# A change to a kernel

A Trainium2 kernel in Tile. Each change is traced through the code before it is run; then its result is given, and at the end why.

## The inputs

From the reference program:

~~~python
kernel_name = 'mk_pixart_seq_d1_seqx_r4_8f379d'
~~~

The reference program's inputs, by name, type and shape:

~~~text
x: float32 [8, 512, 256]
cond_1024: float32 [8, 256]
ctx_1024: float32 [8, 64, 256]
L0_xcond_ln_gamma: float32 [256]
L0_xcond_ln_beta: float32 [256]
L0_xcond_Wq: float32 [256, 256]
L0_xcond_Wk: float32 [256, 256]
L0_xcond_Wv: float32 [256, 256]
L0_xcond_router_W: float32 [768, 3]
L0_xcond_router_b: float32 [3]
L0_xcond_e_w1: float32 [3, 768, 512]
L0_xcond_e_b1: float32 [3, 512]
L0_xcond_e_w2: float32 [3, 512, 256]
L0_xcond_e_b2: float32 [3, 256]
L0_xcond_gate_w1: float32 [768, 256]
L0_xcond_gate_b1: float32 [256]
L0_xcond_gate_w2: float32 [256, 256]
L0_xcond_gate_b2: float32 [256]
L0_xcond_out_w: float32 [256, 256]
L0_xcond_out_b: float32 [256]
~~~

## The kernel

This version passes the check below. Parts that the changes do not touch are left out, as marked.

~~~python
from contextlib import ExitStack
import concourse.bass as bass
import concourse.tile as tile
from concourse import mybir
from concourse.masks import make_identity
from concourse._compat import with_exitstack
F32 = mybir.dt.float32
AF = mybir.ActivationFunctionType
ALU = mybir.AluOpType
AX = mybir.AxisListType
PSUM = bass.MemoryType.PSUM
@with_exitstack
# ... lines 13 to 36 left out
):
    nc = tc.nc
    P = 128
    B, T, H = x.shape
    CT = context.shape[1]
    E, C3, RH = e_w1.shape
    KH = H // P
    NT = T // P
    RC = RH // P
    NE = E * RC
    NCH = NE + H // P
    G0 = E * RH
    R0 = G0 + H
    ED = E - 1
    NP = B // 2
    LN_EPS = 1e-5
    SCALE = float(H) ** -0.5
    const = ctx.enter_context(tc.tile_pool(name="const", bufs=1))
    dram = ctx.enter_context(tc.tile_pool(name="dram", bufs=2, space=bass.MemoryType.DRAM))
    setup = ctx.enter_context(tc.tile_pool(name="setup", bufs=2))
    xpool = ctx.enter_context(tc.tile_pool(name="xpool", bufs=2))
    npool = ctx.enter_context(tc.tile_pool(name="npool", bufs=2))
    work = ctx.enter_context(tc.tile_pool(name="work", bufs=2))
# ... lines 60 to 73 left out
    def h_tile(i, name):
        return hpool.tile([P, E, RC, T], F32, tag=f"h{i}", name=name)
    ident = const.tile([P, P], F32, tag="ident", name="ident")
    eps_t = const.tile([P, 1], F32, tag="eps_t", name="eps_t")
    warm_t = const.tile([P, 1], F32, tag="warm_t", name="warm_t")
    behind_t = const.tile([P, 1], F32, tag="behind_t", name="behind_t")
# ... lines 80 to 84 left out
    TB = 32
    NH = T // 2
    NJ = NH // TB
# ... lines 88 to 102 left out
    def load_x_blocks(b):
        S["xb", b] = xpool.tile([P, KH, T], F32, tag="xb", name=f"xb_{b}")
# ... lines 105 to 139 left out
    NR = NE + 5 * KH + E * KH
    late_rows = []
    r = 0
    for src, n in (
# ... lines 144 to 152 left out
    ):
        if src.shape[0] == B or NE < r < NE + 3 * KH:
            late_rows.append((rows[r : r + n, :], src))
        else:
            nc.gpsimd.dma_start(rows[r : r + n, :], src)
# ... lines 158 to 162 left out
    rb_c = const.tile([ED, 2], F32, tag="rb_c", name="rb_c")
# ... lines 164 to 166 left out
    rwd = const.tile([P, 3 * KH, ED], F32, tag="rwd", name="rwd")
    w1 = const.tile([P, 2 * KH, R0 + ED], F32, tag="w1", name="w1")
    ws = const.tile([P, 3, R0 // (2 * P), P], F32, tag="ws", name="ws")
    S1, S2, S4 = range(3)
    def load_first(g, part):
        src, n = (e_w1[g], RH) if g < E else (gate_w1, H)
        lo = part * KH
        for k in range(KH) if g in (1, 2) and not part else (slice(0, KH),):
            nc.sync.dma_start(
                w1[:, lo : lo + KH, g * RH : g * RH + n][:, k],
                rows_of(src[part * H : (part + 1) * H, :])[:, k],
            )
    def load_anchor(g):
        src = e_w1[g] if g < E else gate_w1
        nc.sync.dma_start(wa[g], rows_of(src[anchor, :]))
    def combine(a, sums, add):
        (a11, a12), (a21, a22) = a
        s1, s2, s4 = sums
# ... lines 185 to 188 left out
    def combine_gate():
        combine(
            [[gw2_sb[:, k, i * P : (i + 1) * P] for k in range(2)] for i in range(2)],
            [gw2s[:, s, :] for s in (S1, S2, S4)],
            nc.gpsimd.tensor_tensor,
        )
    def combine_weights(g):
        n = RH if g < E else H
        qs = slice(g * RH // (2 * P), (g * RH + n) // (2 * P))
        a = w1[:, :KH, g * RH : g * RH + n].rearrange("p k (q i c) -> p k q i c", i=2, c=P)
        combine(
            [[a[:, k, :, i, :] for k in range(2)] for i in range(2)],
            [ws[:, s, qs, :] for s in (S1, S2, S4)],
            nc.gpsimd.tensor_tensor,
        )
    cols = const.tile([P, NR], F32, tag="cols", name="cols")
    b1_c = cols[:, :NCH]
    gamma_c = cols[:, NCH : NCH + KH]
    beta_c = cols[:, NCH + KH : NCH + 2 * KH]
    gb2_c = cols[:, NCH + 2 * KH : NCH + 3 * KH]
    ob_c = cols[:, NCH + 3 * KH : NCH + 4 * KH]
    b2_c = cols[:, NCH + 4 * KH :].rearrange("p (e k) -> p e k", k=KH)
    QB = 32
    condT = const.tile([P, KH, QB], F32, tag="condT", name="condT")
    nc.gpsimd.memset(condT, 0.0)
    vT = const.tile([P, KH, B * CT], F32, tag="vT", name="vT")
    mr = const.tile([P, KH, B, CT], F32, tag="mr", name="mr")
# ... lines 216 to 218 left out
    nc.gpsimd.tensor_copy(w1[:, KH:, R0:], rwd[:, KH : 2 * KH, :])
    for m in range(KH):
        nc.gpsimd.tensor_copy(mr[:, m, :, 0], rwd[:, m, 0:1].to_broadcast([P, B]))
# ... lines 222 to 224 left out
    gg = const.tile([P, H], F32, tag="gg", name="gg")
# ... lines 226 to 232 left out
    def small_transposes():
        pt = bank(2, "pt_rows")
        nc.tensor.transpose(pt[:, :P], rows, ident)
        nc.vector.tensor_copy(cols, pt[:, :NR])
# ... lines 237 to 251 left out
    def transpose_weights(dst, w_sb, i, name):
# ... lines 253 to 258 left out
        nc.scalar.copy(dst.rearrange("p k n -> p (k n)"), pt)
# ... lines 260 to 290 left out
    def keep_keys(m):
        first = m0[:, m * B : (m + 1) * B]
        nc.vector.tensor_tensor(
            mr[:, m, :, 1:], ps_m[m][:, :, 1:], first.unsqueeze(2).to_broadcast([P, B, CT - 1]), ALU.subtract
        )
    rbias = const.tile([P, NP, ED], F32, tag="rbias", name="rbias")
# ... lines 297 to 299 left out
    def router_anchor():
# ... lines 301 to 310 left out
        dst = rrow.rearrange("e (i j) -> e j i", i=2)
        src = ps[:ED, :B].rearrange("e (j i) -> e j i", i=2)
        nc.scalar.activation(dst, src, AF.Identity, bias=rb_c[:, 0:1])
# ... lines 314 to 330 left out
    def store_router_rows(j):
        S["vrd", j] = dram.tile([2, ED, CT], F32, tag="vrd", name=f"vrd_{j}")
        for i in range(2):
            (nc.sync if j else nc.gpsimd).dma_start(
                S["vrd", j][i].rearrange("e c -> c e"), S["vw", j][row_half(i), R0:]
            )
    def spread_router_rows(j):
        vrd = S.pop(("vrd", j))
        S["vr", j] = work.tile([P, ED, 2, TB], F32, tag="vr", name=f"vr_{j}", bufs=1)
# ... lines 340 to 344 left out
    abias = const.tile([P, NCH, B], F32, tag="abias", name="abias")
    ar = {}
    def turned(ps, rows_of_k, weights, first):
        for k in range(KH):
            w = weights[:, k, :].rearrange("p (c i f) -> p i c f", i=P // QB, f=QB)
            for i in range(P // QB):
                dst = ps[i * QB : (i + 1) * QB, first : first + weights.shape[2] // (P // QB)]
                nc.tensor.matmul(
                    dst.rearrange("p (c f) -> p c f", f=QB), rows_of_k[:, k, :], w[:, i, :, :],
                    start=(k == 0), stop=(k == KH - 1),
                )
    def anchor_rows(g):
        ps = bank(3, "ps_ar_e")[:, : KH * QB]
        turned(ps, condT, wa[g], 0)
        ar[g] = setup.tile([P, KH * QB], F32, tag="ar", name="ar_e", bufs=1)
        nc.vector.transpose(ar[g], ps)
    def late_anchors():
        ps = bank(7, "ps_ar")
        for g in range(E):
            turned(ps, condT, wa[g], g * P)
        turned(ps, b2T, ow_sb, E * P)
        blocks = work.tile([P, KH, T], F32, tag="xg", name="ar_blocks", bufs=1)[:, 0, :]
# ... lines 367 to 380 left out
    w2o = const.tile([P, NE, H], F32, tag="w2o", name="w2o")
    w2s = const.tile([P, 3, NE // 2, P], F32, tag="w2s", name="w2s")
    HC = P // 2
    wsub = const.tile([P, 2, 3, E, HC], F32, tag="wsub", name="wsub")
    b2o = const.tile([P, KH, E], F32, tag="b2o", name="b2o")
    b2T = const.tile([P, KH, QB], F32, tag="b2T", name="b2T")
    nc.gpsimd.memset(b2T, 0.0)
    ow_sb = const.tile([P, KH, H], F32, tag="ow_sb", name="ow_sb")
    gw2_sb = const.tile([P, KH, H], F32, tag="gw2_sb", name="gw2_sb")
    gw2s = const.tile([P, 3, P], F32, tag="gw2s", name="gw2s")
    w2 = {}
    def load_blocks(dst, src, halved=0):
        for k, plane in enumerate(dst):
            for i in range(P // TB):
                lo = k * P + i * TB
                n = NH if k * (P // TB) + i < halved else T
                for t in range(0, T, n):
                    nc.sync.dma_start(
                        plane[i * TB : (i + 1) * TB, t : t + n].rearrange("r (j c) -> r j c", c=TB),
                        src[t : t + n, lo : lo + TB].rearrange("(j r) c -> r j c", r=TB),
# ... lines 401 to 412 left out
    def transpose_second(u):
        e, i = u // 2, 2 * (u % 2)
        if u == 0:
            w2["T"] = [
                work.tile([P, T], F32, tag="r22", name="w2T_0", bufs=1),
                work.tile([P, 2, NJ, TB], F32, tag="w", name="w2T_1", bufs=1).rearrange(
# ... lines 419 to 421 left out
        for k in range(KH):
            nc.vector.transpose(
                w2["T"][u % 2][:, k * H : (k + 1) * H], w2[e][k][:, i * P : (i + 2) * P]
            )
    def second_layer(u):
        e, i = u // 2, 2 * (u % 2)
        ps = bank((4, 6, 7, 3)[u % 4], f"ps_w2o_{u}")
        for d in range(2):
            for k in range(KH):
                c = k * H + d * P
                nc.tensor.matmul(
                    ps[:, d * H : (d + 1) * H], w2["T"][u % 2][:, c : c + P], ow_sb[:, k, :],
# ... lines 434 to 439 left out
        if u == 2 * E - 1:
            for p in SPLIT:
                combine_sub(p)
    SPLIT = (2, 4)
# ... lines 444 to 446 left out
        add = nc.gpsimd.tensor_tensor
# ... lines 448 to 463 left out
    def sub_sums(p):
        return [wsub[:, SPLIT.index(p), s] for s in (S1, S2, S4)]
# ... lines 466 to 470 left out
    def sub_temps(j):
        def pieces(flat):
            return [by_e(flat[:, n * E * NH : (n + 1) * E * NH]) for n in range(2)]
        if j == JS:
# ... lines 475 to 480 left out
        held = work.tile([P, 2 * ED * T], F32, tag="pb", name=f"sub_{j}", bufs=1)
# ... lines 482 to 484 left out
    def sub_step(j, p, n):
        (b11, b12), (b21, b22) = sub_blocks(j, p)
        t1, t2 = S["sub", j][p]
        dst, src = {0: (t1, b12), 1: (t1, b11), 5: (t2, b22), 2: (t2, t1), 3: (b12, b22), 4: (b21, t2)}[n]
        if n in (0, 5):
            nc.sync.dma_start(dst, src)
        else:
            nc.gpsimd.dma_start(dst, src, accum_op=ALU.add)
    def sub_operands(j, p, n):
        (a11, a12), (a21, a22) = sub_weights(p)
        s1, s2, s4 = sub_sums(p)
        (b11, b12), (b21, b22) = sub_blocks(j, p)
        t1, t2 = S["sub", j][p]
        return {
            1: (a11, b11), 2: (a12, b21), 3: (s4, b22), 4: (a22, b21),
            5: (s1, t1), 6: (s2, t2), 7: (a21, b12),
        }[n]
    def combine_second(e):
        a = w2o[:, e * RC : (e + 1) * RC, :].rearrange("p (q k) (i c) -> p q k i c", k=2, i=2)
        combine(
            [[a[:, :, k, i, :] for k in range(2)] for i in range(2)],
            [w2s[:, s, e * RC // 2 : (e + 1) * RC // 2, :] for s in (S1, S2, S4)],
# ... lines 507 to 512 left out
                b2o[:, i, 1:], b2o[:, i, 1:], b2o[:, i, 0:1], None, ALU.subtract
            )
        nc.vector.tensor_tensor(b2o[:, :, 0], b2o[:, :, 0], ob_c, ALU.add)
    S = {}
    def statistics(b, t0, t1):
        j, i = b // 2, b % 2
        if b % 2 == 0 and t0 == 0:
            S["mv", j] = work.tile([P, 2, NT, nc.vector.BN_AGGR_DIM], F32, tag="mv", name=f"mv_{j}")
            S["sd", j] = work.tile([P, 2, NT], F32, tag="sd", name=f"sd_{j}")
        for t in range(t0, t1):
            st = work.tile([P, nc.vector.BN_STATS_DIM], F32, tag="st", name=f"st_{b}_{t}")
            nc.vector.bn_stats(st, x_sb[b][:, t, :])
            nc.vector.bn_aggr(S["mv", j][:, i, t, :], st)
    def deviation(j, i):
        nc.scalar.activation(S["sd", j][:, i, :], S["mv", j][:, i, :, 1], AF.Sqrt, bias=eps_t)
    def normalize(b, t0=0, t1=NT):
        mv, sd = (S[n, b // 2][:, b % 2] for n in ("mv", "sd"))
        if t0 == 0:
            S["rstd", b] = work.tile([P, NT], F32, tag="rstd", name=f"rstd_{b}")
            nc.vector.reciprocal(S["rstd", b], sd)
        rstd = S["rstd", b]
        xn = x_sb[b]
        for t in range(t0, t1):
            nc.vector.tensor_scalar(
# ... lines 537 to 543 stand in the diff
            )
        else:
            nc.scalar.activation(
                dst, src, AF.Identity, bias=beta_c[:, k : k + 1], scale=gamma_c[:, k : k + 1]
            )
    def transpose_x(b):
        S["nxT", b] = npool.tile([P, KH, T], F32, tag="nxT", name=f"nxT_{b}")
        for k in range(KH):
            pt = misc(f"pt_x_{b}_{k}")
            for t in range(NT):
                nc.tensor.transpose(
                    pt[:, t * P : (t + 1) * P], S["xn", b][:, t, k * P : (k + 1) * P], ident
                )
            scale_x(S["nxT", b][:, k, :], k, pt, b > k)
    def logits(j):
        if ("lg", j) not in S:
            S["lg", j] = work.tile([P, E, NJ], F32, tag="lg", name=f"lg_{j}")
            nc.gpsimd.memset(S["lg", j][:, 0, :], 0.0)
        return S["lg", j]
    def router_part(b, t0=0, t1=NT):
        j, a = b // 2, b % 2
        lg = logits(j)
        junk = work.tile([P, H], F32, tag="pv", name=f"junk_{b}", bufs=1)
        sums = lg[:, 2, a * NT : (a + 1) * NT]
        if j == 0:
            if t0 == 0:
                S["ls", b] = work.tile([P, NT], F32, tag="ls", name=f"ls_{b}")
            sums = S["ls", b]
        for t in range(t0, t1):
            nc.vector.scalar_tensor_tensor(
                junk, S["xn", b][:, t, :], 1.0, gg, ALU.mult, ALU.mult, accum_out=sums[:, t : t + 1]
            )
        if j == 0 and t1 == NT:
            for h in range(2):
                for q in range(NT):
                    nc.gpsimd.tensor_copy(
                        lg[side(a, h), 2, q::NT], sums[q * TB : (q + 1) * TB, 2 * h : 2 * h + 2]
                    )
    def store_x(b):
        j, a = b // 2, b % 2
        if a == 0:
            S["xd", j] = dram.tile([2, T, H], F32, tag="xd", name=f"xd_{j}")
        for i, h in SIDES:
            nc.sync.dma_start(tile_rows(S["xd", j][i], a, h), S["xn", b][side(i, h), :, :])
    def regroup_x(b):
        xg = work.tile([P, KH, T], F32, tag="xg", name=f"xg_{b}", bufs=1)
        load_blocks([xg[:, k, :] for k in range(KH)], S["xd", b // 2][b % 2])
        S["xg", b] = xg
    def transpose_blocks(b):
        xg = S.pop(("xg", b))
        nxT = npool.tile([P, KH, T], F32, tag="nxT", name=f"nxT_{b}")
# ... lines 595 to 601 stand in the diff
            S["T", j] = work.tile([P, 3, T], F32, tag="T", name=f"T_{j}", bufs=1)
        t1, t2, t4 = (S["T", j][:, i, :] for i in range(3))
        t3 = b12
# ... lines 605 to 610 stand in the diff
            for k in range(KH):
                for i, h in SIDES:
                    nc.tensor.matmul(
                        ps[side(i, h), g * NH : (g + 1) * NH],
                        mr[:, k, 2 * j + i, g * TB : (g + 1) * TB],
                        S["nxT", 2 * j + i][:, k, h * NH : (h + 1) * NH],
                        start=(k == 0),
                        stop=(k == KH - 1),
                    )
        S["ps_s", j] = ps
    def exponents(j):
        ps = S.pop(("ps_s", j))
        w = work.tile([P, 2, NJ, TB], F32, tag="w", name=f"w_{j}", bufs=1)
        S["w", j] = w
        tokens = w.rearrange("p g j c -> p j g c")
        nc.vector.transpose(w.rearrange("p g j c -> p (g j c)"), ps)
        (nc.scalar.copy if j else nc.vector.tensor_copy)(logits(j)[:, 1, :], w[:, 0, :, 0])
        nc.vector.memset(w[:, 0, :, 0], 0.0)
        mx = work.tile([P, NJ], F32, tag="mx", name=f"mx_{j}")
        nc.vector.tensor_reduce(mx, tokens, AX.XY, ALU.max)
        sm = work.tile([P, NJ], F32, tag="sm", name=f"sm_{j}")
        S["sm", j] = sm
        if j == 0:
            nc.vector.tensor_tensor(w, w, by_token(mx), ALU.subtract)
            nc.scalar.activation(w, w, AF.Exp, scale=SCALE)
            return
        nmx = work.tile([P, NJ], F32, tag="nmx", name=f"nmx_{j}")
        nc.vector.tensor_scalar_mul(nmx, mx, -SCALE)
        for t in range(NJ):
            nc.scalar.activation(
                w[:, :, t, :], w[:, :, t, :], AF.Exp, bias=nmx[:, t : t + 1], scale=SCALE,
# ... lines 642 to 649 left out
    def softmax(j):
        w, sm = S["w", j], S.pop(("sm", j))
        rs = work.tile([P, NJ], F32, tag="rs", name=f"rs_{j}")
        nc.vector.reciprocal(rs, sm)
        nc.vector.tensor_tensor(w, w, by_token(rs), ALU.mult)
    def turn_weights(j):
        wT, w = work.tile([P, T], F32, tag="wT", name=f"wT_{j}", bufs=1), S["w", j]
# ... lines 657 to 663 left out
    def evidence_logits(j):
        w, vr = S["w", j], S["vr", j]
        S["le", j] = le = work.tile([P, ED, NJ], F32, tag="le", name=f"le_{j}")
        for e in range(ED):
            pv = work.tile([P, 2, NJ, TB], F32, tag="pv", name=f"pv_{j}_{e}", bufs=1)
# ... lines 669 to 674 left out
    def router_logits(j):
# ... lines 676 to 680 left out
        mx = work.tile([P, NJ], F32, tag="rmx", name=f"rmx_{j}")
# ... lines 682 to 685 left out
    def router_exp(j):
        S["ex", j] = work.tile([P, E, NJ], F32, tag="ex", name=f"ex_{j}")
        nc.scalar.activation(S["ex", j], S.pop(("lg", j)), AF.Exp)
    pr = const.tile([P, TB], F32, tag="pr", name="pr")
    nc.gpsimd.memset(pr, 0.0)
    def router(j):
        ex = S.pop(("ex", j))
        sm = work.tile([P, NJ], F32, tag="rsm", name=f"rsm_{j}")
        nc.vector.tensor_reduce(sm, ex.rearrange("p e j -> p j e"), AX.X, ALU.add)
        rs = work.tile([P, NJ], F32, tag="rrs", name=f"rrs_{j}")
# ... lines 696 to 700 left out
    def spread_probabilities(j):
        n = E * NJ
        prT = work.tile([P, TB], F32, tag="prT", name=f"prT_{j}", bufs=1)
        nc.vector.transpose(prT, pr)
        pd = dram.tile([len(SIDES), E * NH], F32, tag="pd", name=f"pd_{j}")
        for q, (i, h) in enumerate(SIDES):
# ... lines 707 to 709 left out
        first = [work.tile([P, T], F32, tag=f"r1{i + 1}", name=f"pb0_{j}_{i}", bufs=1) for i in range(2)]
        rest = work.tile([P, 2, 2, ED, NH], F32, tag="pb", name=f"pb_{j}", bufs=1)
        for i in range(2):
            nc.gpsimd.dma_start(by_side(first[i]), pd[2 * i : 2 * i + 2, :NH].partition_broadcast(P))
# ... lines 714 to 718 left out
        S["pb", j] = first, rest
    def probabilities(j, i, e):
        first, rest = S["pb", j]
        return rest[:, i, :, e - 1, :] if e else by_side(first[i])
    def by_side(flat):
        return flat.rearrange("p (h t) -> p h t", h=2)
    def value_weights(j, g, copy=nc.scalar.copy, whole=True):
        if ("vw", j) not in S and j > JS:
            S["vw", j] = w1[:, KH, :]
        elif ("vw", j) not in S:
            S["vw", j] = work.tile([P, R0 + ED], F32, tag="vw", name=f"vw_{j}", bufs=1)
        n0, n1 = (g * RH, (g + 1) * RH) if g < E else (G0, R0 + ED)
        vw = S["vw", j][:, n0:n1]
        ps = misc(f"ps_vw_{j}_{g}")[:, : n1 - n0]
        for k in range(KH):
            nc.tensor.matmul(
                ps,
                vT[:, k, j * 2 * CT : (j + 1) * 2 * CT],
                w1[:, KH + k, n0:n1],
# ... lines 738 to 743 left out
    def value_differences(j, g):
        odd = (w1[:, KH, :] if j > JS else S["vw", j])[CT:, g * RH : (g + 1) * RH]
        odd = odd.rearrange("p (q i c) -> p q i c", i=2, c=P)
        nc.vector.tensor_tensor(odd[:, :, 0, :], odd[:, :, 0, :], odd[:, :, 1, :], ALU.subtract)
    JS = NP - 2
    late_v = {}
    def block_rows(n):
        ctx_of = [slice((JS + i) * 2 * CT, (JS + i + 1) * 2 * CT) for i in range(2)]
        v = [[vT[:, k, ctx_of[i]] for k in range(KH)] for i in range(2)]
        free = [vT[:, k, i * P : (i + 1) * P] for k in range(KH) for i in range(2)]
        if n is None:
            (a11, a12), (a21, a22) = v
            s1, s2, s4, s3 = free
            for dst, p, m, op in (
                (s1, a21, a22, ALU.add), (s2, s1, a11, ALU.subtract),
                (s3, a11, a21, ALU.subtract), (s4, a12, s2, ALU.subtract),
            ):
                nc.vector.tensor_tensor(dst, p, m, op)
# ... lines 762 to 765 left out
    def block_columns(part):
        if part not in late_v:
            if part == 0:
                c0, n = 0, RH
                t4 = const.tile([P, RH], F32, tag="late_t4", name="late_t4")
                ts = ow_sb.rearrange("p k n -> p (k n)"), mr[:, :, : B // 2, :], t4
            else:
                c0, n = 2 * RH, RH // 2
                ts = ow_sb[:, 0, :], ow_sb[:, 1, :], mr[:, 0, : B // 2, :].rearrange("p b c -> p (b c)")
            w = [
                [w1[:, KH + k, c0 + i * n : c0 + (i + 1) * n] for i in range(2)] for k in range(KH)
            ]
            late_v[part] = w, ts
# ... lines 779 to 781 left out
    def late_difference(part, n):
        ((b11, b12), (b21, b22)), ts = block_columns(part)
        t1, t2, t4 = (t.rearrange("p k b c -> p k (b c)") if len(t.shape) > 3 else t for t in ts)
        dst, p, m = ((t1, b12, b11), (t2, b22, t1), (b12, b22, b12), (t4, b21, t2))[n]
        wide = next((a for a in (dst, p, m) if len(a.shape) > 2), dst)
        nc.vector.tensor_tensor(like(dst, wide) if len(dst.shape) == 2 else dst,
                                *(like(a, wide) if len(a.shape) == 2 else a for a in (p, m)), ALU.subtract)
    def late_product(part, n, ps, start=False):
        ((b11, b12), (b21, b22)), ts = block_columns(part)
        t1, t2, t4 = (t.rearrange("p k b c -> p k (b c)") if len(t.shape) > 3 else t for t in ts)
        rhs = {1: b11, 2: b21, 3: b22, 4: t4, 5: t1, 6: t2, 7: b12}[n]
        product(like(ps, rhs), block_rows(n), rhs, start)
    def late_homes(part):
        (c0, n) = (0, RH) if part == 0 else (2 * RH, RH // 2)
        first, second = S["vw", JS], w1[:, KH, :]
        return [a[:, c0 + i * n : c0 + (i + 1) * n] for a in (first, second) for i in range(2)]
    def late_values(part, banks):
        n = RH if part == 0 else RH // 2
        u, y, z = (bank(i, f"ps_late_{m}")[:, :n] for i, m in zip(banks, "uyz"))
        def plus(dst, ps):
            nc.vector.tensor_tensor(dst, dst, ps, ALU.add)
        def first():
# ... lines 804 to 817 left out
        def fourth():
# ... lines 819 to 822 left out
            for g in (0, 1) if part == 0 else (2,):
                value_differences(JS, g)
        return first, second, third, fourth
    GROUPS = (NE // 2, *range(NE // 2))
    U, Z, Y = {}, {}, {}
# ... lines 828 to 830 left out
    def half_product(ps, lhsT, rhs, half, start, ts):
        prior_half, prior = last_half.get(ps.name, (half, None))
        if prior_half == half or start:
            ins = product(ps[:, ts], lhsT, rhs, start)
        else:
# ... lines 836 to 844 left out
            ins = product(ps[:, ts], lhsT, rhs, start)
# ... lines 846 to 854 left out
    def silu(j, n, i, d, src=None):
        c = 2 * GROUPS[n] + d
        h = chunk(n, i, d)
        nc.scalar.activation(
            h, h if src is None else src, AF.Silu, bias=abias[:, c, 2 * j + i : 2 * j + i + 1]
# ... lines 860 to 874 left out
    def nx_operands(j, n, which):
        q = GROUPS[n]
        c = 2 * q
        A, Bx, T_ = S["nxT", 2 * j], S["nxT", 2 * j + 1], S["T", j]
        def a(k, d):
            return w1[:, k, (c + d) * P : (c + d + 1) * P]
        dst, lhsT, rhs = {
            1: (U, a(0, 0), A[:, 0, :]),
            2: (Y, a(1, 0), A[:, 1, :]),
            3: (Z, ws[:, S4, q, :], Bx[:, 1, :]),
            4: (U, a(1, 1), T_[:, 2, :]),
            5: (Z, ws[:, S1, q, :], T_[:, 0, :]),
            6: (U, ws[:, S2, q, :], T_[:, 1, :]),
            7: (U, a(0, 1), Bx[:, 0, :]),
        }[which]
        return dst.get(n), lhsT, rhs
    def nx_product(j, n, which, start=False):
        product(*nx_operands(j, n, which), start=start)
    def weigh_chunk(j, m, i, d):
        q = GROUPS[m]
        if d is None:
            b12 = hidden(j, q, 0, 1)
            nc.vector.tensor_tensor(b12, b12, hidden(j, q, 0, 0), ALU.subtract)
# ... lines 898 to 908 left out
    def gate_layer(j, steps):
        n = 0
        def run(point):
            for step in steps.get(point, ()):
                step()
        for i in range(2):
            for k in range(KH):
                S["hg", i, k] = hpool.tile([P, T], F32, tag=f"hg{i}{k}", name=f"hg_{2 * j + i}_{k}")
# ... lines 917 to 919 left out
        run(1)
        nx_product(j, n, 5, True)
        keep_part(n, 1, 1, Z[n])
        run(5)
# ... lines 924 to 926 left out
        run(6)
        nx_product(j, n, 3)
        run(3)
        nx_product(j, n, 7)
        run("sums")
        add(n, 1, 1, U[n])
        run(7)
    SLOTS = (
# ... lines 935 to 944 left out
        "P6.1 P2.2 | g1",
        "P1.3 P3.2 | a00.2",
        "P6.2 P6.1 | g2 g3",
        "P3.2 P1.3 | k10.1 nm0.0",
        "Y.1 P5.3 | nm0.1 k00.3 nm0.2",
        "P5.1 Z.3 | nm0.3 xd0 s00.2 nm1.0 nm1.1",
        "Y.3 P6.2 | k11.1 nm1.2 nm1.3 xd1 xb0 xg xb1",
        "P7.1 P2.1 | w00.2 k10.2 lg0.0",
        "P5.3 P2.3 | a10.2",
        "P6.3 P7.1 | a00.1 s10.2 a00.3 k11.3",
        "P7.2 V.1 | a11.1 s00.1",
        "P1.4 P6.3 | w10.2 s00.3 w00.1",
        "Y.4 P7.2 | s11.1 w00.3 k10.3",
        "P1.6 P1.4 | a11.2",
        "U.1 P3.3 | w11.1 s11.2 lg0.1 k00.4",
# ... lines 960 to 962 left out
        "P6.4 P3.1 | s01.1 lg1.2 lg1.3",
        "P7.3 P4.2 | w01.1",
        "P3.1 P6.4 | df.2 s01.2",
        "P6.6 P7.3 | w01.2 k10.4 a10.1",
        "P3.3 P5.6 | a11.3 s10.1",
        "P1.5 P6.6 | a10.3 s11.3 w10.1",
# ... lines 969 to 973 left out
        "P6.5 P4.3 | s00.4 k11.6 w00.4",
        "P7.6 Z.4 | s01.3",
        "P5.5 P6.5 | w01.3",
        "P2.5 P7.6 | k10.5 k11.5 vs",
        "Y.5 P3.6 | a11.6",
# ... lines 979 to 982 left out
        "U.6 P3.5 | k11.4 a11.5",
        "P2.6 V.6 | a11.4 s11.5 s11.4 w11.5",
        "P3.5 P2.5 | w11.4",
        "P4.5 V.4 | a10.5",
        "U.5 P2.6 | a00.5 s10.5 s00.5",
        "U.4 P3.4 | w10.5 a00.6",
        "P4.4 P4.5 | w00.5 s00.6",
        "P3.6 P4.6 | df.5 s01.5 w00.6",
        "P3.4 P4.4 | s01.6 a10.6",
# ... lines 992 to 1003 left out
    ORDER_3 = (
# ... lines 1005 to 1010 left out
        "ys.1 Z.5/1 P1.5t/0 s10.0 P5.5b/0 P5.2t/0 E2.1/0 cA2.2 P5.2t/1 g0 E2.1/1 P6.1t/0 "
        "cA3.1 P5.5b/1 g1 P6.1t/1 k11.2 P1.5b/0 Y.1/0 g3 P1.5b/1 P5.5t/0 J3.1 ys.2 V10.2 "
        "P5.5t/1 P6.1b/0 Y.1/1 va3.1 P6.1b/1 k11.5 P6.2t/0 E2.2 s00.1 P6.2t/1 g2 Z.4/0 J2.2 "
        "V10.3 Z.4/1 Y.2/0 zs.1 P6.2b/0 Y.2/1 P6.2b/1 va2.2 P5.4t/0 P7.1b/0 s00.2 w00.1 "
# ... lines 1015 to 1019 left out
        "P4.2b/0 P1.4t/0 va3.2 P4.2b/1 s01.1 P6.3t/0 vb2.1 E2.3/0 V10.5 K3.2 E2.3/1 U.2/0 "
        "ys.5 P6.3b/0 U.2/1 P6.3b/1 vb3.2 P4.2t/0 E2.5/0 P6.5t/0 w01.1 E2.5/1 P6.5t/1 Z.6/0 "
        "w11.2 P4.2t/1 Z.6/1 Y.5/0 df.2 P6.5b/0 s01.2 Y.5/1 P6.5b/1 P5.6t/0 P1.6b/0 s00.5 "
        "w01.2 Y.3/0 P1.6b/1 Y.3/1 zs.5 P5.6b/0 P1.4t/1 P5.6b/1 s00.3 w00.5 P1.6t/0 E3.5/0 "
        "P7.5t/0 ys.4 V.5/0 P7.5t/1 V.5/1 w00.3 P1.6t/1 E3.5/1 Y.4/0 P6.4b/0 ys.6 P5.6t/1 "
        "s10.5 P6.4b/1 P6.3t/1 E2.4 k11.6 Y.6/0 w10.5 P6.6b/0 Y.6/1 P7.5b/0 df.5 P6.4t/0 "
        "P6.6b/1 P6.4t/1 zs.3 V10.6 E2.6 Y.4/1 P7.5b/1 zs.4 P6.6t/0 s00.6 P7.3b/0 P6.6t/1 "
# ... lines 1027 to 1045 left out
    SLOTS_0 = (
# ... lines 1047 to 1054 left out
        "P6.1 Z.2 | s00.0 a00.1 lp1.1",
        "Y.2 P4.0 | s00.1 lp1.2",
        "P5.2 V.1 | lp1.3 lx s01.0 rl",
        "P2.2 P6.1 | k11.2",
        "P1.6 P3.1 | k10.1",
        "P1.3 P2.2 | rs",
        "P3.1 P3.2 | a00.2 rx",
        "P6.2 P1.3 | a10.1",
        "P2.3 V.2 | st0.0 c2 cg st0.1",
        "P7.1 P6.2 | st0.2",
        "P1.5 Z.3 | st0.3 k00.3 r k10.2",
        "P3.2 P7.1 | s00.2 st1.0",
        "Y.3 P1.5 | a10.2 s10.1",
        "P6.3 P1.6 | a11.1 s10.2 st1.1 k00.5",
        "P7.2 P2.3 | st1.2 k00.6 st1.3",
        "P1.4 P6.3 | s11.1 a00.3",
# ... lines 1071 to 1118 left out
    def half_layers(j):
# ... lines 1120 to 1122 left out
        def target(kind, n):
            role = kind[0] if kind[0] != "P" else nx_role(kind)
            dst = banks_of[role]
# ... lines 1126 to 1133 left out
        def half(token, k):
            kind, n = token.split(".")
            n = int(n)
            dst, start = target(kind, n)
            rows = row_half(k)
            if kind[0] == "P":
                ps, lhsT, rhs = nx_operands(j, n, int(kind[1]))
                half_product(ps, lhsT[rows, :], rhs[rows, :], k, start, slice(0, T))
                return
            c = 2 * GROUPS[n] + (k if kind in ("Y", "Z") and n else 1 - k if n else kind in ("U", "W"))
            half_product(
                dst[n], S["vw", j][rows, c * P : (c + 1) * P], S["wT", j][rows, :], k, start,
                slice(0, T),
            )
        b0 = 2 * j + 2
        simple = {
            "vw": lambda: [value_differences(j, g) for g in ((1,) if j < JS else () if j == JS else (2,))],
# ... lines 1151 to 1164 left out
        for n in range(4):
            simple[f"v{n}"] = lambda n=n: (
                late_difference(0, n) if j == JS - 1
                else value_differences(j + 1, n) if j == JS and n < E else None
            )
        simple["vs"] = lambda: block_rows(None) if j == JS - 1 else None
        simple["wi"] = lambda: begin_inner() if j == JS else None
# ... lines 1172 to 1178 left out
        def step(token):
# ... lines 1180 to 1191 left out
            kind, n = token.split(".")
# ... lines 1193 to 1220 left out
        for slot in slots:
            products, steps = slot.split("|")
            for k, token in enumerate(products.split()):
                half(token, k)
            for token in steps.split():
                step(token)
        if not j:
            for u, tokens in enumerate(UNITS_0):
                for token in tokens.split():
                    step(token)
                second_layer(u)
        S["late", j] = [lambda t=tokens: [step(x) for x in t.split()] for tokens in late]
    TOP, BOTTOM = row_half(0), row_half(1)
    LOW, HIGH = slice(0, NH), slice(NH, T)
    def inner_tiles():
        first, second = (xpool.tile([P, NT, H], F32, tag="x", name=f"inner_{i}") for i in range(2))
        first, second = (t.rearrange("p t h -> p (t h)") for t in (first, second))
        S["wi"] = (
            first[:, : 2 * E * P].rearrange("p (s m c) -> p s m c", s=2, c=P),
            ow_sb.rearrange("p k n -> p (k n)")[:, : E * P].rearrange("p (m c) -> p m c", c=P),
        )
        S["in"] = second[:, :T], second[:, T:], first[:, 2 * E * P :]
    def inner_factors(p):
        if p == 2:
            w = w1[:, 1, :G0].rearrange("p (m f c) -> p m f c", f=RC, c=P)
            n1, n2 = w[:, :, 0, :], w[:, :, 2, :]
        else:
            w = ws[:, S4, : NE // 2, :].rearrange("p (m f) c -> p m f c", f=2)
# ... lines 1249 to 1252 left out
        add = nc.vector.tensor_tensor
# ... lines 1254 to 1278 left out
    def inner_x(j, steps):
        x2, x3 = (S["nxT", 2 * j + i][:, 1, :] if ("nxT", 2 * j + i) in S else None for i in range(2))
        c1, c2, c3 = S["in"]
        sub = lambda dst, p, q: nc.vector.tensor_tensor(dst, p, q, ALU.subtract)
        todo = {
            "x1": lambda: nc.scalar.copy(c2[TOP, LOW], x2[BOTTOM, HIGH]),
            "x2": lambda: nc.scalar.copy(c1[BOTTOM, LOW], c1[TOP, HIGH]),
            "x3": lambda: nc.scalar.copy(c1[BOTTOM, HIGH], c2[TOP, HIGH]),
            "x4": lambda: nc.scalar.copy(c3[TOP], x3[BOTTOM, HIGH]),
            "d1": lambda: sub(c1[TOP, LOW], x2[TOP, HIGH], x2[TOP, LOW]),
            "d2": lambda: sub(c1[TOP, HIGH], c2[TOP, LOW], c1[TOP, LOW]),
            "d3": lambda: sub(c2[TOP, HIGH], x3[TOP, HIGH], x3[TOP, LOW]),
            "d4": lambda: sub(c2[TOP, LOW], c2[TOP, LOW], x2[TOP, HIGH]),
            "d5": lambda: sub(c1[BOTTOM, LOW], x2[BOTTOM, LOW], c1[BOTTOM, LOW]),
# ... lines 1293 to 1298 left out
    def inner_product(j, p, m, n):
        x = S["nxT", 2 * j + p - 2][:, 1, :]
        c1, c2, c3 = S["in"]
        wide, narrow = S["wi"]
        def a(v):
            q = 2 * m + v
            return w1[:, 1, 2 * q * P : (2 * q + 1) * P] if p == 2 else ws[:, S4, q, :]
# ... lines 1306 to 1315 left out
    def last_half_layers(j):
# ... lines 1317 to 1337 left out
        def run_half(key, half, lhsT, rhs, ts):
            start = key not in banks
            half_product(bank_for(key), lhsT, rhs, half, start, ts)
# ... lines 1341 to 1343 left out
        def products(kind, n, part):
            ts = (LOW, HIGH)[part]
            if kind in EVIDENCE:
# ... lines 1347 to 1351 left out
                run_half(
                    f"{role}.{n}", half, S["vw", j][rows, c * P : (c + 1) * P], S["wT", j][rows, ts], ts
                )
            elif kind[0] == "P":
# ... lines 1356 to 1359 left out
                run_half(f"{'Z' if kind[1] == '5' else 'U'}.{n}", int(half), lhsT[rows, :], rhs[rows, ts], ts)
            elif kind[0] == "E":
                n, p = int(n), int(kind[1])
                m, v = (n - 1) // 2, (n - 1) % 2
                run_half(
                    f"{'Y' if p == 2 else 'X'}.{n}", 1, *inner_product(j, p, m, 4 if v else 2 + part), ts
                )
            else:
                m, p = int(n), int(kind[1])
                s, half, ts = {
                    "I": ((5, 0, HIGH), (1, 0, LOW))[part], "J": (6, p - 2, LOW), "K": (7, 0, LOW),
                }[kind[0]]
                run_half(f"I{p}.{m}", half, *inner_product(j, p, m, s), ts)
        def quarters(p, m):
            return S["h", p - 2, m].rearrange("p r (a t) -> p (r a) t", t=NH)
        def step(token):
            if common(token):
                return
            kind, n = token.split(".")
            part = 0
            if "/" in n:
                n, part = n.split("/")
# ... lines 1382 to 1414 left out
            else:
                i, d = int(kind[1]), int(kind[2])
                src = {"s01": "U"}.get(kind) if not n else {"s00": "Y", "s10": "X", "s01": "U"}.get(kind)
                silu(j, n, i, d, None if src is None else read(f"{src}.{n}"))
        hidden_tiles(j)
        for token in ORDER_3.split():
            step(token)
        S["late", j] = [lambda t=tokens: [step(x) for x in t.split()] for tokens in LATE_3]
    gate_sums = {}
    def gate_differences(j, steps=range(4)):
        (b11, b12), (b21, b22) = [[S["hg", i, k] for i in range(2)] for k in range(2)]
        if 0 in steps:
            gate_sums[j] = [
                work.tile([P, T], F32, tag=tag, name=f"g_{name}_{j}", bufs=n)
                for name, tag, n in (("t2", "r21", 1), ("t3", "yb", 2), ("t4", "yb", 2))
            ]
        t2, t3, t4 = gate_sums[j]
        todo = ((b12, b12, b11), (t2, b22, b12), (t3, t2, b11), (t4, b21, t2))
        for n in steps:
            dst, p, m = todo[n]
            nc.vector.tensor_tensor(dst, p, m, ALU.subtract)
    def outputs(j, steps):
        last = j == NP - 1
        if last:
            for p in SPLIT:
                restore_sub(p)
        def run(point):
            for step in steps.get(point, ()):
                step()
        hg = [[S["hg", i, k] for i in range(2)] for k in range(2)]
        (b11, b12), (b21, b22) = hg
        gw = [[gw2_sb[:, k, i * P : (i + 1) * P] for k in range(2)] for i in range(2)]
        def scratch_x(tag):
            return work.tile([P, T], F32, tag=tag, name=f"g_{tag}_{j}", bufs=1)
        def gate(k, i, src, part=None):
            if part is not None:
                nc.vector.tensor_tensor(hg[k][i], src, part, ALU.add)
                src = hg[k][i]
            nc.scalar.activation(hg[k][i], src, AF.Sigmoid, bias=gb2_c[:, k : k + 1])
        t2, t3, t4 = gate_sums.pop(j)
        g1, g2, g22 = scratch_x("r11"), scratch_x("r12"), scratch_x("r22")
        u, z, y = (bank(i, f"ps_g{n}_{j}") for n, i in (("u", 0), ("z", 2), ("y", 4)))
        product(u, gw[0][0], b11, start=True)
        product(z, gw2s[:, S1, :], b12, start=True)
# ... lines 1459 to 1462 left out
        run("first")
        spares(6, 7, 4)
        product(y, gw[0][1], b21, start=True)
        product(u, gw2s[:, S2, :], t2)
# ... lines 1467 to 1469 left out
        run("second")
        product(z, gw2s[:, S4, :], b22)
        gate(0, 1, g2, z)
        run("third")
        run("values")
        product(u, gw[1][0], t3)
        gate(1, 1, g22, u)
        run("begin")
        weigh_last()
        run("gate")
# ... lines 1480 to 1487 left out
        def fourth_differences():
            def quarters(k, i, e, at):
                return S["h", i, e].rearrange("p c (h t) -> p (c h) t", h=2)[:, at, :]
            for e in range(E):
                for lo, step, op in ((1, 3, ALU.subtract), (0, 5, ALU.add)):
                    d, b21 = (
# ... lines 1494 to 1496 left out
                    nc.vector.tensor_tensor(d, b21, d, op)
        def subtract(dst, other):
            (k, i), (k2, i2), (k3, i3) = dst, *other
# ... lines 1500 to 1505 left out
        def bias_sum(role, i, row):
            r = work.tile([P, T], F32, tag=role, name=f"{role}_{j}", bufs=1)
            nc.scalar.activation(
                by_side(r), probabilities(j, row, 1), AF.Identity, bias=b2o[:, i, 0:1],
                scale=b2o[:, i, 1:2],
# ... lines 1511 to 1516 left out
        def keep(r, ps):
            nc.vector.tensor_tensor(r, r, ps, ALU.add)
        def store(yb, i, row, ts, queues):
            rows_out = out[2 * j + row, ts, :].rearrange("(j r) c -> r j c", r=TB)
            for m in range(P // TB):
                lo = i * P + m * TB
                queues[m % len(queues)].dma_start(
                    rows_out[:, :, lo : lo + TB],
                    yb[m * TB : (m + 1) * TB, ts].rearrange("r (j c) -> r j c", c=TB),
                )
        def finish(r, ps, i, row):
            nc.vector.tensor_tensor(r, r, ps, ALU.add)
            finish_sum(r, i, row)()
        def weigh_sum(r, i, row):
            nc.vector.tensor_tensor(r, r, S["hg", row, i], ALU.mult)
        def finish_sum(r, i, row):
            weigh_sum(r, i, row)
            return turn_sum(r, i, row)
        def turn_sum(r, i, row):
            yb = work.tile([P, T], F32, tag="yb", name=f"yb_{2 * j + row}_{i}")
            nc.vector.transpose(yb, r)
            def send():
                nc.gpsimd.dma_start(yb, S["xb", 2 * j + row][:, i, :], accum_op=ALU.add)
                store(yb, i, row, slice(0, T), (nc.sync,))
            return send
        def finish_early(r, i, row):
            xb = S["xb", 2 * j + row][:, i, :]
            yb = work.tile([P, T], F32, tag="yb", name=f"yb_{2 * j + row}_{i}")
# ... lines 1545 to 1547 left out
        def gated(ps, i, row, ts):
            g = S["hg", row, i][:, ts]
            nc.vector.tensor_tensor(g, ps, g, ALU.mult)
            return g
        def finish_late(r, ps, i, row):
            g = gated(ps, i, row, slice(0, T))
            nc.vector.tensor_tensor(r, r, g, ALU.add)
            nc.vector.transpose(g, r)
            store(g, i, row, slice(0, T), (nc.scalar, nc.sync))
        def split_products(sums, send):
            chain, banks = (
                {p: bank(b, f"ps_{name}{p}_{j}") for p, b in zip(SPLIT, bs)}
                for name, bs in (("chain", (0, 2)), ("split", (5, 4)))
            )
            tile_ = work.tile([P, KH, T], F32, tag="xg", name=f"sub_g_{j}", bufs=1)
            rest = {p: tile_[:, n, :] for n, p in enumerate(SPLIT)}
            near, far = ({p: (TOP, BOTTOM)[sub_rows(p)[n]] for p in SPLIT} for n in range(2))
# ... lines 1565 to 1568 left out
            def both(n):
                todo = [(home(p, n), *sub_operands(j, p, n)) for p in SPLIT]
                for e in range(E):
                    for ps, lhs, rhs in todo:
                        product(ps, lhs[:, e, :], rhs[:, e, :], start=n in (1, 2, 4, 5) and e == 0)
            def read(n, dst, rows, ts):
                for p in SPLIT:
                    src, to = home(p, n), dst[p][rows[p], ts]
                    if ts == slice(0, T):
                        src, to = src.unsqueeze(1).to_broadcast([HC, 2, NH]), by_side(to)
                    nc.scalar.copy(to, src)
            both(1)
            read(1, rest, near, LOW)
            both(2)
            for p in (4, 2):
                sub_step(j, p, 4)
            send()
            run("split")
            both(6)
            read(6, rest, near, HIGH)
            both(5)
            read(5, banks, far, HIGH)
            both(7)
            read(7, rest, far, slice(0, T))
            both(3)
            for p in SPLIT:
# ... lines 1595 to 1602 stand in the diff
        ug = u
        u, y, z = (bank(i, f"ps_{n}2_{j}") for i, n in ((1, "u"), (3, "y"), (5, "z")))
        experts(u, lambda q: a(q, 0, 0), 0, 0, start=True)
        product(ug, gw[1][1], t4)
        gate(1, 0, ug)
        keep(r11, u)
# ... lines 1609 to 1640 stand in the diff
            run("P3")
            experts(u, lambda q: a(q, 1, 0), 0, 0)
            keep(r21, u)
            keep(r22, u)
# ... lines 1645 to 1652 stand in the diff
            return
        def turn_rest(r):
            rest = work.tile([P, 2, NT, P], F32, tag="xg", name="rest", bufs=1)
            for n, part in enumerate((S["hg", 0, 0], r)):
                pt = misc(f"pt_rest_{n}")
                for t in range(NT):
                    ts = slice(t * P, (t + 1) * P)
                    nc.tensor.transpose(pt[:, ts], part[:, ts], ident)
                nc.scalar.copy(rest[:, n, :, :].rearrange("p t c -> p (t c)"), pt)
            return rest
        def token_experts(ps, t):
            for q in range(NQ):
                product(ps, hidden(j, q, 1, 0)[:, t * P : (t + 1) * P], a(q, 0, 1), start=q == 0)
        def finish_rows(y, rest, ps, t, queue):
            nc.vector.tensor_tensor(y, ps, rest[:, 0, t, :], ALU.mult)
            nc.vector.tensor_tensor(y, y, rest[:, 1, t, :], ALU.add)
            queue.dma_start(out[2 * j, t * P : (t + 1) * P, :P], y)
        subtract((0, 1), ((1, 0), (0, 1)))
        experts(z, combo(S4), 1, 1)
        finish_early(r11, 0, 0)
        finish_early(r21, 1, 0)
        finish(r12, z, 0, 1)
        experts(u, lambda q: a(q, 1, 0), 0, 0)
        finish(r22, u, 1, 1)
        rest = turn_rest(r11)
# ... lines 1678 to 1681 left out
        finish_late(r21, u, 1, 0)
        y = work.tile([P, NT, P], F32, tag="yb", name="y_rows")
        for t in range(NT):
            finish_rows(y[:, t, :], rest, tokens[t], t, nc.sync if t % 2 else nc.scalar)
    with tc.manual_schedule(engines=None):
# ... lines 1687 to 1692 left out
        for dst, src in late_rows:
            nc.scalar.dma_start(dst, src)
# ... lines 1695 to 1745 left out
        combine_x(0, nc.vector, (0, 1))
        spares(5, 4, 7, 6)
        scores(0)
        def begin_softmax():
            exponents(0)
            combine_x(0, nc.vector, (2,))
        def end_softmax():
# ... lines 1753 to 1758 left out
            combine_x(0, nc.vector, (3,))
# ... lines 1760 to 1771 left out
        for j in range(NP):
            within, between = {}, {}
            def put(where, n, step, *args):
                where.setdefault(n, []).append(lambda: step(*args))
            spares(7, 5)
            if j == 0:
# ... lines 1778 to 1789 left out
                put(within, "sums", end_softmax)
                put(within, 7, value_product, 2)
                put(within, 7, copy_values)
                put(within, 7, end_setup)
            elif j < JS:
                put(within, 3, value_weights, j, 1, nc.scalar.copy, False)
            elif j == JS:
                first, second, third, fourth = late_values(1, (6, 5, 7))
                put(within, 1, first)
                put(within, 5, second)
                put(within, 6, lambda third=third: third()())
                put(within, 7, fourth)
            if j + 1 < NP:
                b0, b1 = 2 * j + 2, 2 * j + 3
                if j + 2 < NP:
                    put(between, "split", load_x, b0 + 2)
                    put(between, "last", load_x, b1 + 2)
                else:
                    put(between, "first", inner_weights, ((3, 1), (2, 1), (2, 2), (2, 4)))
                    put(between, "second", inner_weights, ((3, 2), (2, 3)))
                    put(between, "third", inner_weights, ((3, 3), (3, 4)))
                    put(between, "P1", inner_x, j + 1, ("x1",))
                put(between, "begin", transpose_blocks, b0)
                put(between, "gate", regroup_x, b1)
# ... lines 1814 to 1819 stand in the diff
                    put(between, "P3", inner_x, j + 1, ("d1", "d2", "d3", "d4", "x2", "x3"))
                if j + 1 == JS:
                    put(between, "P6", lambda: late[1]())
                put(between, "P6", scores, j + 1)
                if j + 1 == JS:
                    put(between, "P6", lambda: late.append(late[2]()))
                if j + 1 < JS:
                    put(between, "P6", value_weights, j + 1, 2, nc.scalar.copy, False)
                    put(between, "P3", value_differences, j + 1, 2)
                put(between, "P6", exponents, j + 1)
                if j + 1 == JS:
                    put(between, "P6", lambda: late.pop()())
# ... lines 1832 to 1842 stand in the diff
                    put(between, "P1", late_start)
                    put(between, "P5", lambda: late[0]())
                put(between, "P7", softmax, j + 1)
                if j + 1 < JS:
                    put(between, "P7", value_weights, j + 1, 0)
                put(between, "P7", evidence_logits, j + 1)
                put(between, "P7", router_logits, j + 1)
                put(between, "turn", turn_weights, j + 1)
                put(between, "turn", router_exp, j + 1)
            gate_layer(j, within)
            (half_layers if j + 1 < NP else last_half_layers)(j)
            outputs(j, between)
_INS = ["x", "cond_1024", "ctx_1024"] + [
    "L0_xcond_" + n
    for n in (
        "ln_gamma", "ln_beta", "Wq", "Wk", "Wv", "router_W", "router_b", "e_w1", "e_b1", "e_w2",
        "e_b2", "gate_w1", "gate_b1", "gate_w2", "gate_b2", "out_w", "out_b",
    )
]
_OUTS = [((8, 512, 256), "float32")]
def kernel(**inputs):
    import numpy as _np
    import concourse.bacc as _bacc
# ... lines 1866 to 1874 left out
    for i, (shape, dtype) in enumerate(_OUTS):
# ... lines 1876 to 1882 left out
~~~

## The check

Each version is built for the chip and then run in the instruction-level simulator with its race detector on. The run must end, and the outputs must be finite and agree with the reference within bounds. A version can fail by a data race, a semaphore race, a deadlock, NaN or inf, wrong values, a read of memory that it has not written, or a refusal by the build. The simulator fills memory that was never written with NaN and refuses most reads of bytes that still belong to an earlier tile. Tile gives a tile its slot at its first write; tiles of one tag take their slots in the order in which the code first writes them, while other ready work may be reordered; a deadlock over slots is found when the kernel is built. The race detector takes semaphore waits and drains, with what follows from them, as order. Queue order serves between TensorE's matmuls and transposes, except in the row-tile case below; on another engine it does not order a compute instruction's write after an earlier compute instruction's read, whatever the distance. It also counts as data races, when nothing orders them, two engines on one PSUM bank and 32-partition quadrant, reads included; two matmuls from different row tiles of one tiling mode into one bank and quadrant; and two Pool instructions in which different Q7 cores both read or both write the same 16 partitions, the cores being counted from each operand's start partition. A wait on an engine's compute instruction covers its earlier compute instructions. Most reads of SBUF or PSUM bytes last written under another tensor's name are refused, padding included.

## Change 1, to the kernel above

~~~diff
--- before.py
+++ after.py
@@ -537,7 +537,17 @@
                 xn[:, t, :], x_sb[b][:, t, :], mv[:, t, 0:1], rstd[:, t : t + 1], ALU.subtract, ALU.mult
             )
         S["xn", b] = xn
-    def scale_x(dst, k, src, vector):
+    signed = const.tile([P, 2 * KH], F32, tag="signed", name="signed")
+    def turn_signs():
+        nc.scalar.mul(signed, cols[:, NCH : NCH + 2 * KH], -1.0)
+        for a in (w1[:, 0, :R0], ws[:, S2], ws[:, S4], *(mr[:, k, 2 + k :: 2, :] for k in range(KH))):
+            nc.scalar.mul(a, a, -1.0)
+    def scale_x(dst, k, src, vector, turned=False):
+        if turned:
+            nc.scalar.activation(
+                dst, src, AF.Identity, bias=signed[:, KH + k : KH + k + 1], scale=signed[:, k : k + 1]
+            )
+            return
         if vector:
             nc.vector.tensor_scalar(
                 dst, src, gamma_c[:, k : k + 1], beta_c[:, k : k + 1], ALU.mult, ALU.add
@@ -595,7 +605,7 @@
         S["nxT", b] = nxT
         for k in range(KH):
             nc.vector.transpose(nxT[:, k, :], xg[:, k, :])
-            scale_x(nxT[:, k, :], k, nxT[:, k, :], False)
+            scale_x(nxT[:, k, :], k, nxT[:, k, :], False, b % 2 == k)
     def combine_x(j, engine, ts=range(4)):
         b11, b21, b12, b22 = (S["nxT", 2 * j + i][:, k, :] for i in range(2) for k in range(KH))
         if 0 in ts:
@@ -605,6 +615,17 @@
         for i, (dst, p, q) in enumerate(((t1, b12, b11), (t2, b22, t1), (t3, b22, b12), (t4, b21, t2))):
             if i in ts:
                 engine.tensor_tensor(dst, p, q, ALU.subtract)
+    def add_x(j, ts):
+        b11, b21, b12, b22 = (S["nxT", 2 * j + i][:, k, :] for i in range(2) for k in range(KH))
+        if 0 in ts:
+            S["T", j] = work.tile([P, 3, T], F32, tag="T", name=f"T_{j}", bufs=1)
+        t1, t2, t4 = (S["T", j][:, i, :] for i in range(3))
+        if 0 in ts:
+            for dst, src in ((t1, b12), (t2, b22), (t4, b21)):
+                nc.sync.dma_start(dst, src)
+        for i, (dst, src) in enumerate(((t1, b11), (t2, t1), (b12, b22), (t4, t2))):
+            if i in ts:
+                nc.gpsimd.dma_start(dst, src, accum_op=ALU.add)
     def scores(j):
         ps = misc(f"ps_s_{j}")
         for g in range(2):
@@ -1595,8 +1616,9 @@
                 nc.vector.tensor_tensor(sums[p], sums[p], rest[p], ALU.add)
             run("last")
             both(4)
-            for p in SPLIT:
+            for i, p in enumerate(SPLIT):
                 keep(sums[p], banks[p])
+                weigh_sum(sums[p], i, 0)
         r11, r22, r12, r21 = (
             bias_sum(f"r{i + 1}{row + 1}", i, row) for i, row in ((0, 0), (1, 1), (0, 1), (1, 0))
         )
@@ -1609,32 +1631,37 @@
         run("P1")
         experts(z, combo(S1), 0, 1, start=True)
         subtract((0, 1), ((1, 1), (0, 1)))
+        keep(r22, z)
+        run("P8")
         weigh_more()
         if not last:
+            run("x0")
             sub_temps(j)
             for n in (0, 5, 1, 2):
                 sub_step(j, 2, n)
-        keep(r22, z)
-        run("P8")
+            run("x1")
         subtract((0, 0), ((0, 1), (0, 0)))
         run("P5")
         experts(u, combo(S2), 0, 1)
         keep(r12, u)
         if not last:
             fourth_differences()
+            sub_step(j, 4, 5)
             if j == JS:
+                run("P6")
                 (b11, b12), _ = sub_blocks(j, 4)
                 nc.vector.tensor_tensor(S["sub", j][4][0], b12, b11, ALU.add)
-            for n in (5,) if j == JS else (0, 5, 1):
-                sub_step(j, 4, n)
-            run("t1")
+            else:
+                for n in (0, 1):
+                    sub_step(j, 4, n)
+            run("x2")
             sub_step(j, 4, 2)
             for p in SPLIT:
                 sub_step(j, p, 3)
-            run("t2")
         else:
             gpsimd_behind(r12[:, 0:1])
-        run("P6")
+        if j != JS:
+            run("P6")
         if not last:
             experts(z, combo(S4), 1, 1)
             finish(r12, z, 0, 1)
@@ -1645,8 +1672,7 @@
             send = finish_sum(r22, 1, 1)
             run("P7")
             split_products({2: r11, 4: r21}, send)
-            finish_sum(r11, 0, 0)()
-            weigh_sum(r21, 1, 0)
+            turn_sum(r11, 0, 0)()
             run("turn")
             turn_sum(r21, 1, 0)()
             run("P4")
@@ -1814,6 +1840,8 @@
                 put(between, "values", value_weights, j + 1, E)
                 put(between, "begin", store_router_rows, j + 1)
                 put(between, "P1", spread_router_rows, j + 1)
+                if j == 0:
+                    put(between, "P1", turn_signs)
                 put(between, "P8", transpose_blocks, b1)
                 if j == JS:
                     put(between, "P8", inner_x, j + 1, ("x4",))
@@ -1832,11 +1860,9 @@
                     put(between, "P3", lambda: late[3]())
                     for n in range(4):
                         put(between, "P3", late_difference, 1, n)
-                for point, ts in (
-                    (("t2", (0, 1)), ("split", (2, 3))) if j == JS
-                    else (("t1", (0,)), ("t2", (1,)), ("P3", (2,)), ("split", (3,)))
-                ):
-                    put(between, point, combine_x, j + 1, nc.gpsimd, ts)
+                for n, ts in enumerate(((0,), (1,), (3,))):
+                    put(between, f"x{n}", add_x, j + 1, ts)
+                put(between, "P6", add_x, j + 1, (2,))
                 if j + 1 == JS:
                     def late_start():
                         late[:] = late_values(0, (0, 2, 4))
~~~

### Trace

1. The diff, hunk by hunk.
 - Hunk 1: new tile `signed` [P, 2*KH] in `const` (tag "signed"); new `turn_signs` writes `signed` and negates in place `w1[:, 0, :R0]`, `ws[:, S2]`, `ws[:, S4]` and slices of `mr`; `scale_x` gains `turned`, which reads `signed`.
 - Hunk 2: `transpose_blocks` passes `b % 2 == k` as `turned`.
 - Hunk 3: new `add_x`, which allocates tag "T", copies on the sync queue and accumulates by DMA from gpsimd.
 - Hunk 4: `weigh_sum` on r11/r21 moves into `split_products`.
 - Hunk 5: `keep(r22, z)` and `run("P8")` move up; points x0, x1, x2 replace t1, t2; P6 moves earlier when j == JS.
 - Hunk 6: `finish_sum(r11, 0, 0)()` becomes `turn_sum`; `weigh_sum(r21, 1, 0)` is removed.
 - Hunk 7: `turn_signs` is put at "P1" for j == 0.
 - Hunk 8: `combine_x` puts become `add_x` puts at x0, x1, x2 and P6.

2. Are the signs consistent? `b % 2 == k` turns (i=0, k=0), which is b11, and (i=1, k=1), which is b22. The old sums were t1 = b12-b11, t2 = b22-t1, t3 = b22-b12, t4 = b21-t2. With B11 = -b11 and B22 = -b22 the adds give t1 = b12+B11 (same), T2 = B22+t1 = -t2, T3 = b12+B22 = -t3, T4 = b21+T2 = b21-t2 (same).
 In `nx_operands`, product 1 is a(0,0)·B11, product 7 is a(0,1)·T3, and both weights lie in the negated `w1[:, 0, :R0]`. Product 3 is S4·B22 and product 6 is S2·T2, both with negated weights. Products 2, 4 and 5 use unturned weights and unturned data. All seven keep their value.

3. Are the scores consistent? `scores(j)` multiplies `mr[:, k, 2*j+i, ...]` by `nxT[2j+i][:, k]`, although the old loop sums over every i and k. Data is turned where i == k. `mr[:, k, 2 + k :: 2, :]` covers batches 2,4,6 for k=0 and 3,5,7 for k=1, which are exactly those pairs for j >= 1. Batches 0 and 1 come through `transpose_x`, whose call `scale_x(S["nxT", b][:, k, :], k, pt, b > k)` leaves `turned` False, and `mr` for them is not negated. This agrees.

4. Inner products of the last pair: x2 is `nxT[2j][:, 1]`, not turned, against `w1[:, 1, ...]`, not negated. x3 is `nxT[2j+1][:, 1]`, turned, against factors built from `ws[:, S4, ...]`, negated from j=0 on. The visible factor sources match in sign; the bodies at 1249-1278 are left out, so no more is claimed.

5. Who writes `signed` before its first read? The only writer printed is `nc.scalar.mul(signed, cols[:, NCH : NCH + 2 * KH], -1.0)` inside `turn_signs`. The tile is new in this diff, so no unchanged left-out line can name it. The only call of `turn_signs` is `put(between, "P1", turn_signs)` under `if j == 0`.
 The reader is `scale_x` with `turned`, reached from `transpose_blocks`. The unchanged line `put(between, "begin", transpose_blocks, b0)` stands under `if j + 1 < NP`. With B=8, NP=4; for j=0 this holds and b0 = 2.

6. Which point of `outputs(0, between)` runs first? The code runs `run("first")`, `run("second")`, `run("third")`, `run("values")`, then `run("begin")`, `weigh_last()`, `run("gate")`. Only after `ug = u`, the second trio of banks and `gate(1, 0, ug)`, `keep(r11, u)` does hunk 5 reach `run("P1")`. `run` calls its steps immediately, in code order.
 Trip k=0 of `transpose_blocks(2)`: 2 % 2 == 0, so `turned` is True. The instruction issued is `nc.scalar.activation(dst, src, AF.Identity, bias=signed[:, KH : KH + 1], scale=signed[:, 0:1])`, that is, columns 2 and 0.
 Trip k=1: 0 == 1 is False, so `gamma_c`/`beta_c` are read, which are written long before.
 Thus the first access to `signed` is a read, at "begin" of j=0, while its first write is at "P1" of the same call.

7. Could scheduling save this? The body stands under `tc.manual_schedule(engines=None)`, and dependencies come from access history in code order: a read followed by a write gives write-after-read, which holds the write behind the read. Both are ScalarE instructions, and the Trainium skill says that ScalarE's queue is strict FIFO, so the later `mul` cannot go ahead of the activation. Nothing supplies the data. Besides, a tile gets its slot at its first write, and this read has none before it.

8. Could "begin" have been meant for a later batch in j=0? For b1=3, `put(between, "P8", transpose_blocks, b1)` comes after P1, and turns only k=1; that read finds `signed` written. For j=1, "begin" handles b=4 after `turn_signs` in outputs(0). So only batch 2, k=0 is hit, but it always runs.

9. `turn_signs` against j=0 readers: the `nx` products of j=0 are issued in `gate_layer(0)` and `half_layers(0)`, before `outputs(0)`, so negating in place at P1 comes after them. `scores(1)` is at P6, after P1. Products and scores of j=1 therefore see negated weights. This closes apart from step 6.

10. `add_x` legality: the accumulating DMAs issue from gpsimd, which the Trainium skill requires for accumulate (SWDGE only). Plain copies go by sync. All operands are SBUF fp32 of [P, T]. The order x0, x1, x2, P6 runs ts 0, 1, 3, 2 for j != JS, while for JS P6 comes before x2; T4 needs only T2, and T3 needs b12 after t1 copied it at x0. Either order is sound, and b22 of batch b1 is ready since P8 now precedes x0.

11. `sub_step(j, 4, 5)` moves ahead, copying b22 to t2 of p=4; steps 0 and 1 still precede 2 for other j, and for JS the t1 sum is made by VectorE before step 2. No changed value follows.

12. Weighing: with i from `enumerate(SPLIT)`, p=2 gives r11 with i=0 and p=4 gives r21 with i=1, as the old `finish_sum(r11, 0, 0)` and `weigh_sum(r21, 1, 0)`. The later calls are `turn_sum` only, so neither is weighed twice.

13. Weighing the findings: the algebra and the moved steps hold where printed. The certain fault, on every schedule, is the read of `signed` at "begin" of j=0, before the `mul` at "P1". It is met before any new product, and the tile has no earlier write. The forecast is a refusal for reading memory that was never written.

Verdict before the run: it reads memory that it has not written, or goes out of bounds (chance of passing: 3 in 100).

### Result

The version read memory that it had not written, or went out of bounds.

~~~text
RuntimeError: Attempt to read data for sbuf tensor signed_131 (id: 31) accessed memory that's uninitialized
~~~

## Trying a fix

Steps 5 to 8 found it: `signed_131` in the message is the tile `signed`, read at "begin" of j=0 before its "P1" write. A repair must write it earlier; moving only that `mul` ahead of `transpose_blocks` leaves the weights' negation at "P1".

~~~diff
--- before.py
+++ after.py
@@ -540,5 +540,4 @@
     signed = const.tile([P, 2 * KH], F32, tag="signed", name="signed")
     def turn_signs():
-        nc.scalar.mul(signed, cols[:, NCH : NCH + 2 * KH], -1.0)
         for a in (w1[:, 0, :R0], ws[:, S2], ws[:, S4], *(mr[:, k, 2 + k :: 2, :] for k in range(KH))):
             nc.scalar.mul(a, a, -1.0)
@@ -1836,4 +1835,6 @@
                     put(between, "third", inner_weights, ((3, 3), (3, 4)))
                     put(between, "P1", inner_x, j + 1, ("x1",))
+                if j == 0:
+                    put(between, "begin", nc.scalar.mul, signed, cols[:, NCH : NCH + 2 * KH], -1.0)
                 put(between, "begin", transpose_blocks, b0)
                 put(between, "gate", regroup_x, b1)
~~~

Steps of one point run in the order of their `put` calls, so the `mul` fills all four columns of `signed` before batch 2 reads columns 0 and 2. The columns of `cols` that it reads already served batches 0 and 1, and no tile is added. The remaining risk is a fault that the early stop hid: the moved P6 for j == JS and the new DMA sums of `add_x` have not yet run to the end. Chance of passing: 77 in 100.

The patched version passed the check.

The run confirms that writing `signed` at "begin", ahead of `transpose_blocks`, cures the fault; the patched version was not run on a chip. It gives up no part of the change: the weights are still negated at "P1", and only the one multiply moves. The hidden faults that the forecast feared did not show. The moved P6 and the sums of `add_x` passed along with the rest, so neither is proven alone. The calls of `small_transposes`, which fills `cols`, and of `transpose_x` stand in left-out lines; that `cols` is written in time rests on the passing run.

## Why change 1 failed

The deciding rule is that of the stated check: most reads of memory that was never written are refused, this activation's read of `signed` among them, and a write that the code issues later does not supply the data. Before the change, `transpose_blocks` scaled with `gamma_c` and `beta_c`, which batches 0 and 1 had already used.

A chip would meet the fault too (not run): the code scales and shifts batch 2's k = 0 block by whatever `signed` holds. The later write cannot help, since ScalarE's queue is strict FIFO, as the Trainium skill gives it, and the read is issued first.

The trace in hindsight. The forecast was right, with the right cause. Steps 5 and 6 decided it, and they hold.

Step 3 is wrong in one clause: the loop in `scores` does not sum over `i`. Its matmuls accumulate over `k` alone, and `i` picks the rows of `ps` through `side(i, h)`. The match of signs that the step finds is not affected.

Step 4 rested on left-out factor bodies. The passing run of the patched version bears out the signs and orders of steps 2 to 4 and 9 to 12, in the simulator only.

To carry over. When a change adds a tile that is filled in a step run at a named point, list the points in the order they run and check that the fill precedes the first reader in the first trip; within one point, go by the order of the `put` calls. Here "begin", where the reader stood, runs before "P1", where the fill stood.
